# Normalised linear attention and gated low-rank feed-forward over sixteen sequences

A Trainium2 kernel in raw Bass, and a series of changes to it. Each change is traced through the code, then its result is given.

Sixteen sequences of 512 tokens pass through a software pipeline in which each step handles up to four neighbouring sequences: `n` gathers and normalises rows, `a` projects queries, keys and values, `b` runs causal attention with a running state, and `c` runs the gated low-rank feed-forward. The tensor engine writes the PSUM buffers `front`, `score`, `oT`, `kv`, `tok` and `cps`; the scalar and vector engines read them, the gpsimd engine gathers and does SBUF arithmetic, and the sync engine stacks operands through DRAM and stores results. Every dependency between engines is held by semaphores that only count up, and `seq.at(per_sequence, k)` turns a position within a sequence into an absolute count. When `b` runs and no `a` is left, the tensor and vector engines use `run_draining`; for the last sequence's feed-forward the tensor engine uses `run_last`.

## The inputs

The reference program's inputs, by name, type and shape:

~~~text
x: int32 [16, 512]
L0_tok_weight: float32 [256, 50257]
L0_tok_bias: float32 [256]
L0_attn_Wq: float32 [256, 256]
L0_attn_Wk: float32 [256, 256]
L0_attn_Wv: float32 [256, 256]
L0_attn_Wo: float32 [256, 256]
L0_attn_Wb: float32 [256, 16]
L0_attn_bb: float32 [16]
L0_ffn_base_W: float32 [256, 256]
L0_ffn_base_b: float32 [256]
L0_ffn_shared_A: float32 [16, 256]
L0_ffn_shared_B: float32 [256, 16]
L0_ffn_routed_A: float32 [6, 16, 256]
L0_ffn_routed_B: float32 [6, 256, 16]
L0_ffn_router_W: float32 [6, 256]
L0_ffn_router_b: float32 [6]
~~~

## The kernel

This version passes the check below. Parts that the changes do not touch are left out, as marked.

~~~python
import numpy as np
import concourse.bass as bass
from concourse import mybir
F32 = mybir.dt.float32
BF16 = mybir.dt.bfloat16
F32R = mybir.dt.float32r
U32 = mybir.dt.uint32
ALU = mybir.AluOpType
ACT = mybir.ActivationFunctionType
AX = mybir.AxisListType
P = 128
SEQS = 16
L = 512
T = L // P
D = 256
KH = D // P
H = 16
DH = D // H
HM = H // KH
PAIRS = H // 2
UNITS = 4
UH = H // UNITS
E = 6
R = 16
AR = E * R + R
NR = AR + E
BR = AR + 1
VZ = 48
EPS_LN = 1e-5
EPS_NORM2 = 1e-12 ** 2
LN_SCALE = 65536.0
ROOT_SCALE = 256.0
RANK_EPS = 1e-6
FRONT = ["q0", "q1", "k0", "k1", "v0", "v1", "n0", "v2", "v3", "n1", "t0", "t1", "t2", "t3"]
FRONT_ACT = [u for u in FRONT if u[0] != "n"]
NF, NFA = len(FRONT), len(FRONT_ACT)
GATE_STEPS = 12
KNORM_STEPS = 3
Q_ORDER = {"high": 0, "middle": 1, "low": 2}
K_ORDER = {"high": 2, "middle": 1, "low": 0}
Q_BLOCKS = [(0, 3, 0), (3, 2, 0), (5, 1, 0)]
K_BLOCKS = [(0, 3, 0), (3, 2, 1), (5, 1, 2)]
BLOCKS = 6
PARTS = 3
STACK_INCS = 16 * (len(Q_BLOCKS) + len(K_BLOCKS))
SR = DH * BLOCKS
class Seq:
    def __init__(self, j, offset):
        self.number = j * 2 + offset
        self.parity = offset % 2
        self.half = j + offset // 2
    def at(self, per_sequence, k):
        return self.number * per_sequence + k
    def at_half(self, per_sequence, k):
        return self.half * per_sequence + k
def is_first(seq):
    return isinstance(seq.number, int) and seq.number == 0
def wait_for(engine, semaphore, value):
    if isinstance(value, int) and value <= 0:
        return
    engine.wait_ge(semaphore, value)
def stand(engine, semaphore):
    engine.sem_inc(semaphore, 1)
def v_heads(buffer, t, pair, n):
    x = buffer[:, t, pair:pair + n, :].rearrange("p g (three d) -> p g three d", d=DH)
    return x[:, :, 0:3:2, :]
def steps(engine, run):
    def step(j, s, loop=False):
        stages = ((s + 2, Seq(j, s + 2)), (s + 1, Seq(j, s + 1)), (s, Seq(j, s)), (s - 1, Seq(j, s - 1)))
        run(*[seq if loop or 0 <= number < SEQS else None for number, seq in stages])
    for s in range(-2, 2):
        step(0, s)
# ... lines 73 to 77 left out
def build(nc, tokens, table, tok_bias, w_q, w_k, w_vb, bb, w_o, w_base, w_ar, w_b, router_b,
          ident_in, causal_in, headmask_in, order_in, scratch, out):
    from contextlib import ExitStack
    with ExitStack() as ctx:
        def sb(name, shape, dt=F32):
            return ctx.enter_context(nc.sbuf_tensor(name, shape, dt))
        def ps(name, shape):
            return ctx.enter_context(nc.psum_tensor(name, shape, F32))
        def sem(name):
            return ctx.enter_context(nc.semaphore(name))
# ... lines 88 to 188 left out
        vz_ready = sem("vz_ready")
        qlow_ready = sem("qlow_ready")
        klow_ready = sem("klow_ready")
        qsq_low_ready = sem("qsq_low_ready")
        x_low_ready = sem("x_low_ready")
        x_turned = sem("x_turned")
        front_ready = sem("front_ready")
        scored = sem("scored")
        oT_ready = sem("oT_ready")
        kv_ready = sem("kv_ready")
        wo_ready = sem("wo_ready")
        cps_ready = sem("cps_ready")
        ffn_ready = sem("ffn_ready")
        front_out = sem("front_out")
        x_out = sem("x_out")
        h_ready = sem("h_ready")
        xn_ready_act = sem("xn_ready_act")
        qmid_ready = sem("qmid_ready")
        kmid_ready = sem("kmid_ready")
        qsq_high_ready = sem("qsq_high_ready")
        ln1_done = sem("ln1_done")
        rstd1_ready = sem("rstd1_ready")
        qln_done = sem("qln_done")
        rq_ready = sem("rq_ready")
        ez_ready = sem("ez_ready")
# ... lines 214 to 249 left out
        def y_bank(b, k):
            return cps if b or k == 0 else score[0][:].rearrange("p u l -> p (u l)")
# ... lines 252 to 259 left out
        LOADED = 16 * len(loads)
        with nc.Block() as block:
            @block.sync
            def _(sp):
                sp.dma_start(idx_all[:], tokens).then_inc(idx_loaded, 16)
                sp.dma_start(bias_tok[:], tok_bias.partition_broadcast(P)).then_inc(bias_loaded, 16)
                sp.dma_start(ident[:], ident_in).then_inc(ident_loaded, 16)
                for i, w in enumerate((w_q, w_k)):
# ... lines 268 to 270 left out
                def stack(a, x, part, low_ready, written, stacked, blocks):
# ... lines 272 to 276 left out
                    stand(sp, sp_stood)
                    wait_for(sp, scored, a.at(T * UNITS, -T * UNITS))
                    for block_, n, i in blocks:
                        sp.dma_start(stacked[DH * block_:DH * (block_ + n)].rearrange("p h k l -> p (h k l)"),
                                     parts[i:i + n].rearrange("i (d h) n -> (i d) (h n)", d=DH)) \
                          .then_inc(stack_landed[a.parity], 16)
                def run(n, a, b, c):
                    if a:
                        stack(a, 0, qpart, qlow_ready, qpart_written, qs[a.parity], Q_BLOCKS)
                        stack(a, 1, kpart, klow_ready, kpart_written, ks[a.parity], K_BLOCKS)
                    if c:
                        if b:
                            sp.wait_ge(out_ready, c.at(T, T))
                            sp.dma_start(out_t[c.number], h2[c.parity][:]).then_inc(stored, 16)
                        else:
                            for t in range(T):
                                sp.wait_ge(out_ready, c.at(T, t + 1))
                                sp.dma_start(out_t[c.number][:, t, :], h2[c.parity][:, t, :]).then_inc(stored, 16)
                steps(sp, run)
                sp.wait_ge(stored, 16 * (SEQS - 1 + T))
            @block.gpsimd
            def _(pool):
                def gather(n):
                    nc.gpsimd.tensor_copy(idx[:], idx_all[:, bass.ds(n * T, T)]).then_inc(idx_copied, 1)
                    pool.wait_ge(idx_copied, n + 1)
                    stand(pool, pool_stood)
                    for t in range(T):
                        nc.gpsimd.indirect_dma_start(
                            out=rows[:, t, :], out_offset=None, in_=table,
                            in_offset=bass.IndirectOffsetOnAxis(ap=idx[:, t:t + 1], axis=0),
                        ).then_inc(gathered, 16)
                pool.wait_ge(idx_loaded, 16)
                gather(0)
                nc.gpsimd.memset(gate[:], 1.0)
                nc.gpsimd.memset(aw[:], 1.0).then_inc(pool_set, 1)
                pool.wait_ge(pool_set, 1)
                def low(a, part, order_of, mid_ready, low_ready):
                    pool.wait_ge(mid_ready, a.at(1, 1))
                    nc.gpsimd.tensor_tensor(part[:, order_of["low"], :, :], rest[:],
                                            part[:, order_of["middle"], :, :], ALU.subtract) \
                        .then_inc(low_ready, 1)
                def qsq_low(a, m):
                    pool.wait_ge(qsq_high_ready, a.at(KH, m + 1))
                    nc.gpsimd.tensor_tensor(qsq_part[1][:], rq[a.parity][:, m, :], qsq_part[0][:], ALU.subtract) \
                        .then_inc(qsq_low_ready, 1)
                def run(n, a, b, c):
                    if n:
                        wait_for(pool, h_ready, n.at(T, 0))
                        if not is_first(n):
                            gather(n.number)
                    if a:
                        low(a, qpart, Q_ORDER, qmid_ready, qlow_ready)
                    if n:
                        if is_first(n):
                            pool.wait_ge(bias_loaded, 16)
                        pool.wait_ge(gathered, n.at(16 * T, 16 * T))
                        for t in range(T):
                            nc.gpsimd.tensor_tensor(rows[:, t, :], rows[:, t, :], bias_tok[:],
                                                    ALU.add).then_inc(rows_ready, 1)
                    if a:
                        qsq_low(a, 0)
                        low(a, kpart, K_ORDER, kmid_ready, klow_ready)
                        qsq_low(a, 1)
                    if n:
                        pool.wait_ge(nmr1_ready, n.at(1, 1))
                        wait_for(pool, x_turned, n.at(KH, 0))
                        stand(pool, pool_stood)
                        for t in range(T // 2):
                            nc.gpsimd.tensor_scalar(xn[:, t, :], rows[:, t, :], rstd1[:, t:t + 1],
                                                    nmr1[:, t:t + 1], ALU.mult, ALU.add).then_inc(xn_ready, 1)
                    if a and is_first(a):
                        nc.gpsimd.memset(vz[0][:], 0.0)
                        nc.gpsimd.memset(vz[1][:], 0.0).then_inc(pad_set, 1)
                        pool.wait_ge(pad_set, 1)
                    if n:
                        if not is_first(n):
                            pool.wait_ge(x_out, n.at(KH, KH))
                            nc.gpsimd.tensor_tensor(xT_low[:], xT[:], xT_high[:], ALU.subtract) \
                                .then_inc(x_low_ready, 1)
                    if a:
                        pool.wait_ge(knorm, a.at(KNORM_STEPS, KNORM_STEPS))
                        wait_for(pool, oT_ready, a.at(T, -T))
                        for t in range(T):
                            v3 = vraw[:, t, 0:D].rearrange("p (g two d) -> p g two d", two=2, d=DH)
                            s3 = vscale[:, t, :].rearrange("p (g two) -> p g two", two=2).unsqueeze(3) \
                                .broadcast_to([P, PAIRS, 2, DH])
                            nc.gpsimd.tensor_tensor(v_heads(vz[a.parity], t, 0, PAIRS), v3, s3, ALU.mult) \
                                .then_inc(vz_ready, 1)
                    if b:
                        pool.wait_ge(nmr2_ready, b.at(1, 1))
                        wait_for(pool, cps_ready, b.at(4, -2))
                        stand(pool, pool_stood)
                        for t in range(T // 2):
                            nc.gpsimd.tensor_scalar(yn[:, t, :], h2[b.parity][:, t, :], rstd2[:, t:t + 1],
                                                    nmr2[:, t:t + 1], ALU.mult, ALU.add).then_inc(yn_ready, 1)
                steps(pool, run)
            @block.scalar
            def _(act):
                nc.scalar.preload_act_table_set("natural_log_exp_and_others")
                act.wait_ge(vec_set, 1)
                def out_of(a, name, dst, src):
                    nc.scalar.activation(dst, src, ACT.Copy).then_inc(front_out, 1)
                def ready(a, name):
                    act.wait_ge(front_ready, a.at(NF, FRONT.index(name) + 1))
                    return front[FRONT.index(name) % 2]
                def norm_q(a, m):
# ... lines 383 to 385 left out
                    nc.scalar.activation(rq[a.parity][:, m, :], rq[a.parity][:, m, :], ACT.Exp, scale=-0.5) \
                        .then_inc(rq_ready, 1)
                def take_v(a, t):
                    src = ready(a, f"v{t}")
                    wait_for(act, vz_ready, a.at(T, t + 1 - T))
                    out_of(a, f"v{t}", vraw[:, t, :], src[:, 0:D + H])
                def take_k(a, t):
                    src = ready(a, f"t{t}")
                    act.wait_ge(klow_ready, a.at(1, 1))
                    nc.scalar.activation(ksq[:, t, :], src[:, 0:D], ACT.Square)
                    out_of(a, f"t{t}", ktok[:, t, :], src[:, 0:D])
# ... lines 397 to 403 left out
                def take_kT(a, m):
                    src = ready(a, f"k{m}")
                    wait_for(act, kpart_written, a.at(16, 0))
                    nc.scalar.activation(kpart[:, K_ORDER["high"], m, :], src[:], ACT.Copy)
                    out_of(a, f"k{m}", kT[:, m, :], src[:])
                def qsq_high(a, m):
                    if m:
                        act.wait_ge(front_ready, a.at(NF, FRONT.index("n0") + 1))
                    else:
                        wait_for(act, front_ready, a.at(NF, FRONT.index("n1") + 1 - NF))
                    nc.scalar.activation(qsq_part[0][:], rq[a.parity][:, m, :], ACT.Copy).then_inc(qsq_high_ready, 1)
                def middle(a, part, rest_ready, mid_ready):
                    act.wait_ge(rest_ready, a.at(1, 1))
                    nc.scalar.activation(part, rest[:], ACT.Copy).then_inc(mid_ready, 1)
                def take_y(b, c, k):
                    act.wait_ge(cps_ready, c.at(4, k + 1))
                    nc.scalar.activation(yT[:, k, :], y_bank(b, k)[:, 0:L], ACT.Copy).then_inc(cps_out, 1)
                def turned_out(n, k):
                    act.wait_ge(x_turned, n.at(KH, k + 1))
                    nc.scalar.activation(xT_high[:, k, :], front[k][:], ACT.Copy)
                    nc.scalar.activation(xT[:, k, :], front[k][:], ACT.Copy).then_inc(x_out, 1)
# ... lines 425 to 437 left out
                def run(n, a, b, c):
                    if a:
                        take_q(a, 0)
                        take_q(a, 1)
                        take_kT(a, 0)
                        middle(a, qpart[:, Q_ORDER["middle"]], qrest_ready, qmid_ready)
                    if c:
                        take_y(b, c, 0)
                    if a:
                        take_kT(a, 1)
                    if c:
                        take_y(b, c, 1)
                    if a:
                        take_v(a, 0)
                        qsq_high(a, 0)
                        middle(a, kpart[:, K_ORDER["middle"]], krest_ready, kmid_ready)
                        take_v(a, 1)
                    if c:
                        act.wait_ge(gating, c.at(GATE_STEPS, 3))
                        nc.scalar.activation(elog[:], lsub[:], ACT.Exp).then_inc(elog_ready, 1)
                    if n:
                        rstd_1(n)
                    if a:
                        qsq_high(a, 1)
                        take_v(a, 2)
                    if n:
                        norm_1(n)
                    if a:
                        take_v(a, 3)
                        norm_q(a, 0)
                    if n:
# ... lines 469 to 473 left out
                    if c:
                        act.wait_ge(cps_ready, c.at(4, 4))
                        nc.scalar.activation(awT[:], cps[0:BR, :], ACT.Copy).then_inc(cps_out, 1)
                    if a:
                        for t in range(1, T):
# ... lines 479 to 493 left out
                    if n:
                        for t in range(T):
                            wait_for(act, h2_ready, n.at(T, -2 * T + t + 1))
                            nc.scalar.activation(h[n.parity][:, t, :], rows[:, t, :], ACT.Copy).then_inc(h_ready, 1)
                    if b:
                        act.wait_ge(nmr2_ready, b.at(1, 1))
# ... lines 500 to 506 left out
            def _(dve):
# ... lines 508 to 510 left out
                for i, w in enumerate((wq, wk)):
                    nc.vector.tensor_copy(w[0][:], w_raw[:, i]).then_inc(w_high_ready, 1)
                    dve.wait_ge(w_high_ready, i + 1)
                    nc.vector.tensor_tensor(w[1][:], w_raw[:, i], w[0][:], ALU.subtract).then_inc(w_split, 1)
                def mask(b, t, *units):
                    for u in units:
                        dve.wait_ge(scored, b.at(T * UNITS, UNITS * t + u + 1))
                        if u == 0:
                            wait_for(dve, oT_ready, b.at(T, t))
                        nc.vector.tensor_tensor(
                            probs[:, u, :, :], score[u % 2][:],
                            causal[:].unsqueeze(1).broadcast_to([P, UH, P]), ALU.mult).then_inc(masked, 1)
                def attn_out(b, t):
                    dve.wait_ge(oT_ready, b.at(T, t + 1))
                    wait_for(dve, wo_ready, b.at(T, t - 1))
                    if t == 0:
                        dve.wait_ge(rq_ready, b.at(KH, KH))
                    nc.vector.scalar_tensor_tensor(
                        attnT[t % 2][:], oT[:], ROOT_SCALE, rq[b.parity][:, :, t * P:t * P + P],
                        ALU.mult, ALU.mult).then_inc(attn_ready, 1)
                def state_out(b, t):
                    dve.wait_ge(kv_ready, b.at(T - 1, t + 1))
                    nc.vector.tensor_tensor(state[:], kv[:], headmask[:].unsqueeze(1).broadcast_to([P, KH, P]),
                                            ALU.mult).then_inc(state_ready, 1)
                def residual1(b, t):
                    dve.wait_ge(wo_ready, b.at(T, t + 1))
                    if t == 0:
                        wait_for(dve, stored, b.at(16, -16))
                    nc.vector.tensor_tensor(h2[b.parity][:, t, :], tok[:], h[b.parity][:, t, :],
                                            ALU.add).then_inc(h2_ready, 1)
                    dve.wait_ge(h2_ready, b.at(T, t + 1))
                    nc.vector.bn_stats(st2[:, t, :], h2[b.parity][:, t, :]).then_inc(stats2, 1)
                def residual2(a, b, c, t):
                    if b and not a:
                        dve.wait_ge(ffn_ready, c.at(T, (t | 1) + 1))
                    else:
                        dve.wait_ge(ffn_ready, c.at(T, t + 1))
                    y = h2[c.parity][:, t, :]
                    nc.vector.tensor_tensor(y, ffn_bank(a, b, t), y, ALU.add).then_inc(out_ready, 1)
                def clamp_q(a, m):
                    name = f"n{m}"
                    dve.wait_ge(front_ready, a.at(NF, FRONT.index(name) + 1))
                    nc.vector.tensor_scalar(rq[a.parity][:, m, :], front[FRONT.index(name) % 2][:], EPS_NORM2, None,
                                            ALU.max).then_inc(qn2_ready, 1)
                def gate_a(c):
                    dve.wait_ge(cps_ready, c.at(4, 3))
                    r = cps[:, 0:T * NR].rearrange("p (t n) -> p t n", n=NR)
                    nc.vector.tensor_tensor(logit[:], r[:, :, AR:NR], brouter[:].unsqueeze(1).broadcast_to([P, T, E]),
                                            ALU.add).then_inc(gating, 1)
                    dve.wait_ge(gating, c.at(GATE_STEPS, 1))
                    nc.vector.tensor_reduce(lmax[:], logit[:], AX.X, ALU.max).then_inc(gating, 1)
# ... lines 562 to 579 left out
                def gate_b(c):
# ... lines 581 to 585 left out
                    dve.wait_ge(gating, c.at(GATE_STEPS, 7))
                    nc.vector.tensor_reduce(esum[:], esel[:], AX.X, ALU.add).then_inc(gating, 1)
                    dve.wait_ge(gating, c.at(GATE_STEPS, 8))
                    nc.vector.scalar_tensor_tensor(gden[:], eall[:], RANK_EPS, esum[:], ALU.mult, ALU.add) \
# ... lines 590 to 595 left out
                def gate_c(c):
                    dve.wait_ge(gating, c.at(GATE_STEPS, 11))
                    r = cps[:, 0:T * NR].rearrange("p (t n) -> p t n", n=NR)
                    nc.vector.tensor_tensor(
                        aw[:, :, 0:AR].rearrange("p t (e r) -> p t e r", r=R),
                        r[:, :, 0:AR].rearrange("p t (e r) -> p t e r", r=R),
                        gate[:].unsqueeze(3).broadcast_to([P, T, E + 1, R]), ALU.mult).then_inc(gating, 1)
                def knorm_v(a):
# ... lines 604 to 607 left out
                    dve.wait_ge(kn2_done, a.at(1, 1))
                    nc.vector.tensor_scalar(kn2c[:], kn2[:], EPS_NORM2, None, ALU.max).then_inc(knorm, 1)
                def beta_of(a):
                    dve.wait_ge(ez_ready, a.at(1, 1))
                    nc.vector.tensor_scalar(ez1[:], ez[:], 1.0, None, ALU.add).then_inc(beta_steps, 1)
                    dve.wait_ge(beta_steps, a.at(2, 1))
                    nc.vector.reciprocal(beta[:], ez1[:]).then_inc(beta_steps, 1)
                def v_factor(a):
                    dve.wait_ge(beta_steps, a.at(2, 2))
                    dve.wait_ge(rk_ready, a.at(1, 1))
                    nc.vector.scalar_tensor_tensor(vscale[:], beta[:], ROOT_SCALE, rk[:], ALU.mult, ALU.mult) \
                        .then_inc(knorm, 1)
                def remainder(a, src, part, high, slot_free, rest_ready, done):
                    dve.wait_ge(front_out, a.at(NFA, done))
                    wait_for(dve, slot_free[0], slot_free[1])
                    nc.vector.tensor_tensor(rest[:], src[:], part[:, high, :, :], ALU.subtract).then_inc(rest_ready, 1)
                def shift(seq, mean_var, rstd, rstd_ready, nmr, nmr_ready):
                    dve.wait_ge(rstd_ready, seq.at(1, 1))
                    nc.vector.scalar_tensor_tensor(nmr[:], mean_var[:, :, 0], -1.0, rstd[:], ALU.mult, ALU.mult) \
                        .then_inc(nmr_ready, 1)
                def stats_1(n):
                    for t in range(T):
                        dve.wait_ge(rows_ready, n.at(T, t + 1))
                        last = nc.vector.bn_stats(st1[:, t, :], rows[:, t, :])
                    last.then_inc(stats1, 1)
                    dve.wait_ge(stats1, n.at(1, 1))
                    stand(dve, vec_stood)
                    for t in range(T):
                        last = nc.vector.bn_aggr(mv1[:, t, :], st1[:, t, :])
                    last.then_inc(var1_ready, 1)
                def var_2(b):
                    dve.wait_ge(stats2, b.at(T, T))
                    stand(dve, vec_stood)
                    for t in range(T):
                        last = nc.vector.bn_aggr(mv2[:, t, :], st2[:, t, :])
                    last.then_inc(var2_ready, 1)
                def beta_logits(a):
                    dve.wait_ge(front_out, a.at(NFA, FRONT_ACT.index("v3") + 1))
                    nc.vector.tensor_tensor(zb[:], vraw[:, :, D:D + H], bbeta[:].unsqueeze(1).broadcast_to([P, T, H]),
                                            ALU.add).then_inc(knorm, 1)
                def run_draining(b, c):
                    mask(b, 1, 0)
                    attn_out(b, 0)
                    mask(b, 1, 1)
                    state_out(b, 0)
                    mask(b, 1, 2, 3)
                    mask(b, 2, 0)
                    attn_out(b, 1)
                    state_out(b, 1)
                    mask(b, 2, 1)
                    residual1(b, 0)
                    mask(b, 2, 2, 3)
                    gate_a(c)
                    mask(b, 3, 0)
                    attn_out(b, 2)
                    state_out(b, 2)
                    mask(b, 3, 1)
                    residual1(b, 1)
                    mask(b, 3, 2, 3)
                    gate_rank(c)
                    residual1(b, 2)
                    attn_out(b, 3)
                    gate_b(c)
                    gate_c(c)
                    residual1(b, 3)
                    var_2(b)
                    residual2(None, b, c, 0)
                    residual2(None, b, c, 1)
                    shift(b, mv2, rstd2, rstd2_ready, nmr2, nmr2_ready)
                    residual2(None, b, c, 2)
                    residual2(None, b, c, 3)
                def run(n, a, b, c):
                    if b and not a:
                        return run_draining(b, c)
                    if a and is_first(a):
                        dve.wait_ge(x_out, KH)
                        nc.vector.tensor_tensor(xT_low[:], xT[:], xT_high[:], ALU.subtract).then_inc(x_low_ready, 1)
                        dve.wait_ge(loaded, LOADED)
                        dve.wait_ge(pool_set, 1)
                        nc.vector.tensor_copy(headmask_r[:], headmask[:]).then_inc(headmask_ready, 1)
                    if a:
                        remainder(a, qT[a.parity], qpart, Q_ORDER["high"], (klow_ready, a.at(1, 0)), qrest_ready,
                                  FRONT_ACT.index("q1") + 1)
                    if b:
                        if is_first(b):
                            mask(b, 0, 0, 1, 2, 3)
                        mask(b, 1, 0)
                        attn_out(b, 0)
                        mask(b, 1, 1)
                        state_out(b, 0)
                        mask(b, 1, 2, 3)
                    if a:
                        remainder(a, kT, kpart, K_ORDER["high"], (qlow_ready, a.at(1, 1)), krest_ready,
                                  FRONT_ACT.index("k1") + 1)
                    if n:
                        stats_1(n)
                    if b:
                        mask(b, 2, 0)
                        attn_out(b, 1)
                        state_out(b, 1)
# ... lines 708 to 727 left out
                        gate_b(c)
                    if b:
                        attn_out(b, 3)
                    if c:
                        gate_c(c)
                    if b:
                        residual1(b, 2)
                    if a:
                        beta_logits(a)
                    if b:
                        residual1(b, 3)
                        var_2(b)
                    if a and b:
                        mask(a, 0, 0, 1)
                    if c:
                        residual2(a, b, c, 0)
                    if a:
                        knorm_v(a)
                    if c:
                        residual2(a, b, c, 1)
                    if a:
                        beta_of(a)
                        v_factor(a)
                    if b:
                        shift(b, mv2, rstd2, rstd2_ready, nmr2, nmr2_ready)
                    if a and b:
                        mask(a, 0, 2)
                    if c:
                        residual2(a, b, c, 2)
                    if a and b:
                        mask(a, 0, 3)
                    if c:
                        residual2(a, b, c, 3)
                steps(dve, run)
            @block.tensor
            def _(pe):
                pe.wait_ge(ident_loaded, 16)
                def front_bank(a, name):
                    u = FRONT.index(name)
                    before = FRONT[u - 2]
                    lap = 0 if u >= 2 else -1
                    if before[0] == "n":
                        wait_for(pe, qn2_ready, a.at(KH, int(before[1]) + 1 + lap * KH))
                    else:
                        wait_for(pe, front_out, a.at(NFA, FRONT_ACT.index(before) + 1 + lap * NFA))
                    return front[u % 2]
                def n_x(n, a, k):
# ... lines 775 to 785 left out
                    mm.then_inc(x_turned, 1)
                def a_qk(a, name, w, m):
                    dst = front_bank(a, f"{name}{m}")
                    if is_first(a):
                        pe.wait_ge(w_split, 2)
                    pe.wait_ge(x_out, a.at(KH, KH))
                    products = ((0, xT_high), (1, xT_high), (0, xT_low))
                    for i, (w_part, x) in enumerate(products):
                        if i == len(products) - 1:
                            pe.wait_ge(x_low_ready, a.at(1, 1))
                        for k in range(KH):
                            mm = nc.tensor.matmul(dst[:], w[w_part][:, k, m * P:m * P + P], x[:, k, :],
                                                  start=(k == 0 and i == 0),
                                                  stop=(k == KH - 1 and i == len(products) - 1))
                    mm.then_inc(front_ready, 1)
# ... lines 801 to 816 left out
                def a_k(n, a, t):
                    dst = front_bank(a, f"t{t}")
                    if n and t < 2:
                        pe.wait_ge(x_out, n.at(KH, t + 1))
                    pe.wait_ge(front_out, a.at(NFA, FRONT_ACT.index("k1") + 1))
                    for m in range(KH):
                        mm = nc.tensor.transpose(dst[:, m * P:m * P + P], kT[:, m, t * P:t * P + P],
                                                 ident[:])
                    mm.then_inc(front_ready, 1)
                def b_scores(b, t, u):
                    if t == 0 and u == 0:
                        pe.wait_ge(stack_landed[b.parity], b.at_half(STACK_INCS, STACK_INCS))
                    wait_for(pe, masked, b.at(T * UNITS, UNITS * t + u - 1))
                    for i in range(UH):
                        m, head = divmod(u * UH + i, HM)
                        mm = nc.tensor.matmul(score[u % 2][:, i, :], ks[b.parity][:, head, m, t * P:t * P + P],
                                              qs[b.parity][:, head, m, t * P:t * P + P], start=True, stop=True)
                    mm.then_inc(scored, 1)
                def b_heads(b, t):
                    pe.wait_ge(vz_ready, b.at(T, t + 1))
                    pe.wait_ge(masked, b.at(T * UNITS, UNITS * (t + 1)))
                    wait_for(pe, attn_ready, b.at(T, t))
                    if t:
                        pe.wait_ge(state_ready, b.at(T - 1, t))
                    for m in range(KH):
                        if t:
                            nc.tensor.matmul(oT[:, m, :], state[:, m, :], qT[b.parity][:, m, t * P:t * P + P],
                                             start=True, stop=False, skip_group_check=True)
                        for odd in range(2):
                            for g in range(4):
                                head = 2 * g + odd
                                mm = nc.tensor.matmul(
                                    oT[32 * g:32 * g + 32, m, :],
                                    vz[b.parity][:, t, 4 * m + g, DH * odd:DH * odd + 2 * DH],
                                    probs[:, 2 * m + head // UH, head % UH, :],
                                    start=(t == 0 and odd == 0), stop=(odd == 1), skip_group_check=True)
                    mm.then_inc(oT_ready, 1)
# ... lines 854 to 860 left out
                    mm.then_inc(kv_ready, 1)
                def b_project(b, t):
                    pe.wait_ge(attn_ready, b.at(T, t + 1))
                    if t == 0:
                        wait_for(pe, out_ready, b.at(T, -T))
                    else:
                        pe.wait_ge(h2_ready, b.at(T, t))
                    for m in range(KH):
                        mm = nc.tensor.matmul(tok[:], attnT[t % 2][:, m, :], wo[:, m, :],
                                              start=(m == 0), stop=(m == KH - 1))
                    mm.then_inc(wo_ready, 1)
                def c_y(b, c, k):
                    if k == 0:
                        wait_for(pe, out_ready, c.at(T, 0))
                    elif b:
                        pe.wait_ge(cps_out, c.at(3, 1))
                    for t in range(T):
                        if t < T // 2:
                            pe.wait_ge(yn_ready, c.at(T // 2, t + 1))
                        else:
                            pe.wait_ge(yn_ready_act, c.at(T // 2, t + 1 - T // 2))
                        mm = nc.tensor.transpose(y_bank(b, k)[:, t * P:t * P + P], yn[:, t, k * P:k * P + P], ident[:])
                    mm.then_inc(cps_ready, 1)
                def c_lowrank(c, tiles):
                    pe.wait_ge(cps_out, c.at(3, 2))
                    for t in tiles:
                        for k in range(KH):
                            mm = nc.tensor.matmul(cps[:, t * NR:t * NR + NR], yT[:, k, t * P:t * P + P], war[:, k, :],
                                                  start=(k == 0), stop=(k == KH - 1))
                    if t == T - 1:
                        mm.then_inc(cps_ready, 1)
                def c_turn(c):
                    pe.wait_ge(gating, c.at(GATE_STEPS, GATE_STEPS))
                    for t in range(T):
                        mm = nc.tensor.transpose(cps[0:BR, t * P:t * P + P], aw[:, t, :], ident[:])
                    mm.then_inc(cps_ready, 1)
                def c_base(a, b, c, t):
                    shared = b and not a
                    if a and t == 1:
                        pe.wait_ge(h2_ready, b.at(T, T))
                    elif a and t:
                        pe.wait_ge(out_ready, c.at(T, t - 1))
                    elif shared and t == 0:
                        pe.wait_ge(front_out, b.at(NFA, NFA))
                    for k in range(KH):
                        nc.tensor.matmul(ffn_bank(a, b, t), yT[:, k, t * P:t * P + P], wbase[:, k, :],
                                         start=(k == 0 and not (shared and t % 2)), stop=False,
                                         skip_group_check=bool(shared))
                def c_low(a, b, c, t):
                    pe.wait_ge(cps_out, c.at(3, 3))
                    nc.tensor.matmul(ffn_bank(a, b, t), awT[:, t * P:t * P + P], wb[:], start=False, stop=True,
                                     skip_group_check=bool(b and not a)).then_inc(ffn_ready, 1)
                def c_ffn(a, b, c, t):
                    if t % 2 == 0:
                        pe.wait_ge(cps_out, c.at(3, 3))
                    c_base(a, b, c, t)
                    c_low(a, b, c, t)
                def run_draining(b, c):
                    b_scores(b, 1, 0)
                    b_scores(b, 1, 1)
                    b_heads(b, 0)
                    b_state(b, 0)
                    c_y(b, c, 0)
                    b_scores(b, 1, 2)
                    c_y(b, c, 1)
                    b_scores(b, 1, 3)
                    b_scores(b, 2, 0)
                    c_lowrank(c, (0, 1))
                    b_heads(b, 1)
                    b_state(b, 1)
                    b_scores(b, 2, 1)
                    c_lowrank(c, (2, 3))
                    b_project(b, 0)
                    b_scores(b, 2, 2)
                    c_base(None, b, c, 0)
                    b_scores(b, 2, 3)
                    b_scores(b, 3, 0)
                    c_base(None, b, c, 1)
                    b_heads(b, 2)
                    b_state(b, 2)
                    b_scores(b, 3, 1)
                    b_project(b, 1)
                    b_scores(b, 3, 2)
                    c_base(None, b, c, 2)
                    b_scores(b, 3, 3)
                    b_project(b, 2)
                    b_heads(b, 3)
                    c_base(None, b, c, 3)
                    b_project(b, 3)
                    c_turn(c)
                    for t in range(T):
                        c_low(None, b, c, t)
                def run_last(c):
                    c_y(None, c, 0)
                    c_y(None, c, 1)
                    c_lowrank(c, range(T))
                    for t in range(T):
                        c_base(None, None, c, t)
                    c_turn(c)
                    for t in range(T):
                        c_low(None, None, c, t)
                def run(n, a, b, c):
                    if b and not a:
                        return run_draining(b, c)
                    if c and not b:
                        return run_last(c)
                    if a:
                        a_qk(a, "q", wq, 0)
                        a_qk(a, "q", wq, 1)
                    if b and is_first(b):
                        a_qk(a, "k", wk, 0)
                        for u in range(UNITS):
                            b_scores(b, 0, u)
                    if b:
                        b_heads(b, 0)
                        b_scores(b, 1, 0)
                    if a and not (b and is_first(b)):
                        a_qk(a, "k", wk, 0)
                    if b:
                        b_scores(b, 1, 1)
                        b_state(b, 0)
                    if c:
                        c_y(b, c, 0)
                    if a:
                        a_qk(a, "k", wk, 1)
                    if b:
                        b_scores(b, 1, 2)
                    if c:
                        c_y(b, c, 1)
# ... lines 990 to 1029 left out
                        n_x(n, a, 0)
                    if b:
                        b_heads(b, 3)
                        b_project(b, 2)
                    if a:
                        a_k(n, a, 0)
                    if n:
                        n_x(n, a, 1)
                    if c:
                        c_turn(c)
                    if b:
                        b_project(b, 3)
                    if a and b:
                        b_scores(a, 0, 0)
                    if a:
                        a_k(n, a, 1)
                        a_k(n, a, 2)
                    if a and b:
                        b_scores(a, 0, 1)
                    if c:
                        c_ffn(a, b, c, 0)
                    if a:
                        a_k(n, a, 3)
                    if c:
                        c_ffn(a, b, c, 1)
                    if a and b:
                        b_scores(a, 0, 2)
                    if c:
                        c_ffn(a, b, c, 2)
                    if a and b:
                        b_scores(a, 0, 3)
                    if c:
                        c_ffn(a, b, c, 3)
                steps(pe, run)
def kernel(x, L0_tok_weight, L0_tok_bias, L0_attn_Wq, L0_attn_Wk, L0_attn_Wv, L0_attn_Wo, L0_attn_Wb,
           L0_attn_bb, L0_ffn_base_W, L0_ffn_base_b, L0_ffn_shared_A, L0_ffn_shared_B, L0_ffn_routed_A,
           L0_ffn_routed_B, L0_ffn_router_W, L0_ffn_router_b):
    import concourse.bacc as bacc
    from concourse.bass_utils import run_bass_kernel_spmd
    def row(v):
        return np.asarray(v).reshape(-1)
    def by_dimension(w):
        return np.asarray(w).reshape(D, KH, HM, DH).transpose(0, 1, 3, 2).reshape(D, D)
# ... lines 1073 to 1097 left out
    args = [nc.dram_tensor(name, a.shape, U32 if name == "tokens_in" else mybir.dt.from_np(a.dtype),
                           kind="ExternalInput").ap() for name, a in arrays.items()]
    result = nc.dram_tensor("result", (SEQS * L, D), F32, kind="ExternalOutput").ap()
    scratch = nc.dram_tensor("scratch", (2, 2, PARTS, P, KH * L), BF16, kind="Internal").ap()
# ... lines 1102 to 1105 left out
~~~

## The check

Each version is built for the chip and then run in the instruction-level simulator with its race detector on. The run must end, and the outputs must be finite and agree with the reference within bounds. A version can fail by a data race (a PSUM bank conflict among them), a semaphore race, a deadlock, NaN or inf, wrong values, a read of memory that it has not written, or a refusal by the build. The simulator fills memory that was never written with NaN and refuses most reads of bytes that still belong to an earlier tile.

## Change 1, to the kernel above

~~~diff
--- before.py
+++ after.py
@@ -671,11 +671,9 @@
                     gate_c(c)
                     residual1(b, 3)
                     var_2(b)
-                    residual2(None, b, c, 0)
-                    residual2(None, b, c, 1)
                     shift(b, mv2, rstd2, rstd2_ready, nmr2, nmr2_ready)
-                    residual2(None, b, c, 2)
-                    residual2(None, b, c, 3)
+                    for t in range(T):
+                        residual2(None, b, c, t)
                 def run(n, a, b, c):
                     if b and not a:
                         return run_draining(b, c)
@@ -945,15 +943,16 @@
                     b_scores(b, 3, 3)
                     b_project(b, 2)
                     b_heads(b, 3)
-                    c_base(None, b, c, 3)
                     b_project(b, 3)
                     c_turn(c)
+                    c_base(None, b, c, 3)
                     for t in range(T):
                         c_low(None, b, c, t)
                 def run_last(c):
                     c_y(None, c, 0)
                     c_y(None, c, 1)
                     c_lowrank(c, range(T))
+                    pe.wait_ge(out_ready, c.at(T, 0))
                     for t in range(T):
                         c_base(None, None, c, t)
                     c_turn(c)
~~~

The change moves the draining `residual2` calls behind `shift`, moves `c_base` for tile 3 behind `c_turn`, and adds an `out_ready` wait to `run_last`. Two things are to be checked: whether the new orders of `run_draining` on the two engines can complete without a circular wait, and whether the later `c_base` for tile 3 still accumulates correctly in the bank it shares with tile 2.

On the vector engine the tail is now `gate_c`, `residual1(b, 3)`, `var_2`, `shift`, then four `residual2`. On the tensor engine it is `b_project(b, 3)`, `c_turn`, `c_base` for tile 3, then four `c_low`. `b_project(b, 3)` needs `attn_out(b, 3)`, `c_turn` needs `gating` at 12 from `gate_c`, and `c_low` needs the `awT` copy; those vector calls all precede `shift`. `shift` waits for `rstd2_ready`, whose variance `var_2` has just posted. `residual2` feeds `out_ready`, taken by the store and by `run_last`, behind every `c_low`. The chain runs one way, without a circle.

In draining, `start=(k == 0 and not (shared and t % 2))` is true for tile 2 at `k == 0` and false for tile 3. The Trainium skill (PSUM — Partial Sum Buffer) states that such a start clears the written bits of the whole bank, and that later matmuls overwrite clear columns and add to set ones. Tile 3's 256 columns therefore begin by overwriting and then accumulate. The intervening `c_turn` writes `cps`, and matmuls complete in program order, so the sum stays correct.

Verdict: it passes the check.

Result: the version passed the check.

## Change 2, on top of change 1

~~~diff
--- before.py
+++ after.py
@@ -55,6 +55,8 @@
         return self.half * per_sequence + k
 def is_first(seq):
     return isinstance(seq.number, int) and seq.number == 0
+def adds_bias_early(seq):
+    return isinstance(seq.number, int) and seq.number < 2
 def wait_for(engine, semaphore, value):
     if isinstance(value, int) and value <= 0:
         return
@@ -326,9 +328,7 @@
                             gather(n.number)
                     if a:
                         low(a, qpart, Q_ORDER, qmid_ready, qlow_ready)
-                    if n:
-                        if is_first(n):
-                            pool.wait_ge(bias_loaded, 16)
+                    if n and not adds_bias_early(n):
                         pool.wait_ge(gathered, n.at(16 * T, 16 * T))
                         for t in range(T):
                             nc.gpsimd.tensor_tensor(rows[:, t, :], rows[:, t, :], bias_tok[:],
@@ -450,8 +450,11 @@
                     if a:
                         take_v(a, 0)
                         qsq_high(a, 0)
+                        if is_first(a):
+                            take_v(a, 1)
                         middle(a, kpart[:, K_ORDER["middle"]], krest_ready, kmid_ready)
-                        take_v(a, 1)
+                        if not is_first(a):
+                            take_v(a, 1)
                     if c:
                         act.wait_ge(gating, c.at(GATE_STEPS, 3))
                         nc.scalar.activation(elog[:], lsub[:], ACT.Exp).then_inc(elog_ready, 1)
@@ -627,6 +630,11 @@
                         .then_inc(nmr_ready, 1)
                 def stats_1(n):
                     for t in range(T):
+                        if adds_bias_early(n):
+                            dve.wait_ge(bias_loaded, 16)
+                            dve.wait_ge(gathered, n.at(16 * T, 16 * T))
+                            nc.vector.tensor_tensor(rows[:, t, :], rows[:, t, :], bias_tok[:],
+                                                    ALU.add).then_inc(rows_ready, 1)
                         dve.wait_ge(rows_ready, n.at(T, t + 1))
                         last = nc.vector.bn_stats(st1[:, t, :], rows[:, t, :])
                     last.then_inc(stats1, 1)
@@ -687,8 +695,6 @@
                         remainder(a, qT[a.parity], qpart, Q_ORDER["high"], (klow_ready, a.at(1, 0)), qrest_ready,
                                   FRONT_ACT.index("q1") + 1)
                     if b:
-                        if is_first(b):
-                            mask(b, 0, 0, 1, 2, 3)
                         mask(b, 1, 0)
                         attn_out(b, 0)
                         mask(b, 1, 1)
@@ -735,7 +741,7 @@
                     if b:
                         residual1(b, 3)
                         var_2(b)
-                    if a and b:
+                    if a:
                         mask(a, 0, 0, 1)
                     if c:
                         residual2(a, b, c, 0)
@@ -748,11 +754,11 @@
                         v_factor(a)
                     if b:
                         shift(b, mv2, rstd2, rstd2_ready, nmr2, nmr2_ready)
-                    if a and b:
+                    if a:
                         mask(a, 0, 2)
                     if c:
                         residual2(a, b, c, 2)
-                    if a and b:
+                    if a:
                         mask(a, 0, 3)
                     if c:
                         residual2(a, b, c, 3)
@@ -868,8 +874,10 @@
                                               start=(m == 0), stop=(m == KH - 1))
                     mm.then_inc(wo_ready, 1)
                 def c_y(b, c, k):
-                    if k == 0:
+                    if k == 0 and b:
                         wait_for(pe, out_ready, c.at(T, 0))
+                    elif k == 0:
+                        pe.wait_ge(cps_out, c.at(3, 0))
                     elif b:
                         pe.wait_ge(cps_out, c.at(3, 1))
                     for t in range(T):
@@ -966,14 +974,10 @@
                     if a:
                         a_qk(a, "q", wq, 0)
                         a_qk(a, "q", wq, 1)
-                    if b and is_first(b):
-                        a_qk(a, "k", wk, 0)
-                        for u in range(UNITS):
-                            b_scores(b, 0, u)
                     if b:
                         b_heads(b, 0)
                         b_scores(b, 1, 0)
-                    if a and not (b and is_first(b)):
+                    if a:
                         a_qk(a, "k", wk, 0)
                     if b:
                         b_scores(b, 1, 1)
@@ -1038,12 +1042,12 @@
                         c_turn(c)
                     if b:
                         b_project(b, 3)
-                    if a and b:
+                    if a:
                         b_scores(a, 0, 0)
                     if a:
                         a_k(n, a, 1)
                         a_k(n, a, 2)
-                    if a and b:
+                    if a:
                         b_scores(a, 0, 1)
                     if c:
                         c_ffn(a, b, c, 0)
@@ -1051,11 +1055,11 @@
                         a_k(n, a, 3)
                     if c:
                         c_ffn(a, b, c, 1)
-                    if a and b:
+                    if a:
                         b_scores(a, 0, 2)
                     if c:
                         c_ffn(a, b, c, 2)
-                    if a and b:
+                    if a:
                         b_scores(a, 0, 3)
                     if c:
                         c_ffn(a, b, c, 3)
~~~

The change moves the first two sequences' bias add to the vector engine, moves the first sequence's opening scores and masks a step earlier, and makes the last `c_y` wait on `cps_out`. Two things are to be checked: whether every access to `rows` stays ordered between `gathered` and the next gather, and whether the earlier `b_scores` and `mask` calls leave no circular wait.

Each `gather` posts 4 × 16 on `gathered`. For sequences 0 and 1 `stats_1` waits for 64 and 128, so all four gathers have landed before any add. Each add posts `rows_ready`, and `dve.wait_ge(rows_ready, n.at(T, t + 1))` holds its `bn_stats`; the statistics leading to `nmr1_ready`, which the gpsimd read of `rows` awaits, follow all adds. The gathers of sequences 1 and 2 wait for `h_ready` at 4 and 8, behind the vector engine's adds and its `bias_loaded` wait, so gpsimd's own adds resume `rows_ready` at 9. Access stays ordered.

`a` exists without `b` only at `s = -1`. There `b_scores` for units 0 and 1 computes `masked` waits of -1 and 0, which are skipped, so `a_k` for tiles 1 to 3 is issued before unit 2 waits for 1. `mask(a, 0, 0, 1)` needs only `scored` 1 and 2; `knorm_v` and `v_factor` then find every `a_k` issued. `mask(a, 0, 3)` posts the fourth `masked` that `b_heads(b, 0)` needs. No circle forms.

The last `c_y` waits for `cps_out` at 45, the previous `awT` copy, and `run_last` still waits for `out_ready` at 60 before `c_base`.

Verdict: it passes the check.

Result: the version passed the check.

## Change 3, to the kernel above

~~~diff
--- before.py
+++ after.py
@@ -870,8 +870,10 @@
                                               start=(m == 0), stop=(m == KH - 1))
                     mm.then_inc(wo_ready, 1)
                 def c_y(b, c, k):
-                    if k == 0:
+                    if k == 0 and b:
                         wait_for(pe, out_ready, c.at(T, 0))
+                    elif k == 0:
+                        pe.wait_ge(cps_out, c.at(3, 0))
                     elif b:
                         pe.wait_ge(cps_out, c.at(3, 1))
                     for t in range(T):
@@ -954,6 +956,7 @@
                     c_y(None, c, 0)
                     c_y(None, c, 1)
                     c_lowrank(c, range(T))
+                    pe.wait_ge(out_ready, c.at(T, 0))
                     for t in range(T):
                         c_base(None, None, c, t)
                     c_turn(c)
~~~

The change makes the last step's first `c_y` wait on `cps_out` instead of `out_ready`, and places the `out_ready` wait before the `c_base` loop of `run_last`. Two things are to be checked: whether the waits before `c_base` cover every earlier `residual2` read of the `ffn_bank` banks, and whether `cps` and `score[0]` are free when `c_y` writes them.

`residual2` posts `out_ready` on the very instruction that reads `ffn_bank(a, b, t)`, four times per sequence. In `run_last` `c` is sequence 15, so `pe.wait_ge(out_ready, c.at(T, 0))` asks for 60 = 15 × 4, all four reads of every sequence up to 14. Sequence 15's own `residual2` needs `ffn_ready` from `c_low` issued after this wait, so it cannot supply any of the 60. The four `c_low` that sequence 14 needs stand ahead in `run_draining`, so the wait is met. Every earlier `residual2` read of the `ffn_bank` banks is covered before `c_base` writes.

`c_y` at `k == 0` writes `cps`. Its count `c.at(3, 0)` is 45, the third increment of sequence 14, posted by the `awT` copy. That copy follows `c_turn`, which follows `gating` at 12 and so the `cps` reads of `gate_a` and `gate_c`. At `k == 1`, `y_bank` gives `score[0]`, last read by `mask(b, 3, 2)`; `b_heads(b, 3)` waited for all 16 `masked` counts of sequence 15 before `run_last`. Sequence 14's feed-forward tiles lie in the `front` banks, for which draining `c_base` waits on `front_out`, so its `residual2` reads neither buffer. Both are free.

Verdict: it passes the check.

Result: the version passed the check.

## Change 4, on top of change 1

~~~diff
--- before.py
+++ after.py
@@ -868,8 +868,10 @@
                                               start=(m == 0), stop=(m == KH - 1))
                     mm.then_inc(wo_ready, 1)
                 def c_y(b, c, k):
-                    if k == 0:
+                    if k == 0 and b:
                         wait_for(pe, out_ready, c.at(T, 0))
+                    elif k == 0:
+                        pe.wait_ge(cps_out, c.at(3, 0))
                     elif b:
                         pe.wait_ge(cps_out, c.at(3, 1))
                     for t in range(T):
~~~

The change makes the last step's first `c_y` wait for `cps_out` at `c.at(3, 0)` instead of `out_ready`, while `run_last` keeps its own `out_ready` wait. Two things are to be checked: whether that `cps_out` count means `cps` has been fully read, and whether no bank that `residual2` still reads is written before the `out_ready` wait in `run_last`.

The new count is 15 × 3 = 45. Each sequence posts `cps_out` from `take_y` 0, `take_y` 1 and the `awT` copy, so 45 is sequence 14's `awT` copy. It reads what `c_turn` wrote, and `c_turn` waited for `gating` at 12, the increment on `gate_c`'s read of `cps`; `gate_a`'s read is count 1. The draining `c_low` calls wait for this same 45 on the tensor engine. `cps` has been fully read.

Before its `out_ready` wait `run_last` writes `cps` (`c_y` 0, then `c_lowrank`) and `score[0]` (`c_y` 1). Sequence 14's feed-forward tiles lie in the `front` banks, for which draining `c_base` waits on `front_out`. They cannot lie in `cps`, which keeps the low-rank products until `gate_c` and then takes the `c_turn` transposes, while tiles opened earlier still await `c_low`. `score[0]` carries scores until `mask(b, 3, 2)`, which `b_heads(b, 3)` awaits. So neither write touches a bank that `residual2` reads, and `out_ready` at 60 covers all four `residual2` calls before `c_base`.

Verdict: it passes the check.

Result: the version passed the check.

## Change 5, on top of change 2

~~~diff
--- before.py
+++ after.py
@@ -632,7 +632,7 @@
                     for t in range(T):
                         if adds_bias_early(n):
                             dve.wait_ge(bias_loaded, 16)
-                            dve.wait_ge(gathered, n.at(16 * T, 16 * T))
+                            dve.wait_ge(gathered, n.at(16 * T, 16 * (t + 1)))
                             nc.vector.tensor_tensor(rows[:, t, :], rows[:, t, :], bias_tok[:],
                                                     ALU.add).then_inc(rows_ready, 1)
                         dve.wait_ge(rows_ready, n.at(T, t + 1))
~~~

The change lets the early bias add of tile `t` wait for `gathered` to reach `16 * (t + 1)` within its sequence instead of the full `16 * T`. Two things are to be checked: whether that count guarantees that `rows[:, t, :]` has landed completely, and whether later users of `rows` remain ordered behind all T gathers and bias adds.

`gather` issues four indirect DMAs in a loop, one per tile, each with `.then_inc(gathered, 16)` on one semaphore and with no wait between them. For sequence 0 the new counts are 16, 32, 48 and 64. The Trainium skill (DMA: Bandwidth & Descriptors) states that a DMA runs on up to 16 engines that each add 1 as their share lands, and that with several DMAs in flight on one semaphore an intermediate value does not tell which bytes have landed. For `t = 0`, 16 can be made of increments from any of the four gathers, the last one included, while part of `rows[:, 0, :]` is still outstanding. The count does not guarantee that this tile has landed.

At `t = 3` the count is 64, all four gathers, and the gpsimd read of `rows` sits behind `nmr1_ready`, after `stats_1`; those users remain ordered. The first add and its `bn_stats` do not: they run on the ambiguous count, and a late gather write can land over the sum and erase the bias. The wait on `gathered` is a semaphore race.

Verdict: it fails with a semaphore race.

Result: the version failed with a semaphore race.

~~~text
SemaphoreRace: DVE (I-1405) waits for semaphore $105 gathered >= 16, which can be met by Pool (I-233) (incremented it to 16) and also by Pool (I-242) (incremented it to 64): on hardware the wait may pass after either.
~~~
